# A change to a kernel

A Trainium2 kernel in raw Bass. Each change is traced through the code before it is run; then its result is given, and at the end why.

## The inputs

The reference program's inputs, by name, type and shape:

~~~text
L0_attn_x: float32 [4, 1024, 128]
L0_attn_ema_out: float32 [128]
L0_attn_logit_decay: float32 []
L0_attn_log_tau: float32 []
L0_attn_log_blend: float32 []
L0_attn_logit_blend_seq: float32 []
L0_ffn_router_W: float32 [128, 8]
L0_ffn_router_b: float32 [8]
L0_ffn_W1: float32 [8, 128, 512]
L0_ffn_b1: float32 [8, 512]
L0_ffn_W2: float32 [8, 512, 128]
L0_ffn_b2: float32 [8, 128]
L0_c: float32 [4, 128]
L0_wmod: float32 [128, 768]
~~~

## The kernel

This version passes the check below.

~~~python
import concourse.bass as bass
from concourse import mybir
from contextlib import ExitStack
f32, bf16, i32 = mybir.dt.float32, mybir.dt.bfloat16, mybir.dt.int32
ALU = mybir.AluOpType
ACT = mybir.ActivationFunctionType
AX = mybir.AxisListType
B, T, D = 4, 1024, 128
P = 128
NT = T // P
E, F = 8, 512
FC = F // P
TOKENS = B * T
TILES = (TOKENS + E * (P - 1)) // P
REGION = TOKENS + P
DUMMY = TILES - TOKENS // P
H2, X1, GG, TOK = 0, D, 2 * D, 3 * D
ROW = 3 * D + 4
LN_EPS = 1e-5
GELU_A = 0.044715
GELU_C = 0.7978845608028654
MASKED = -4.0
SLOTS = 6
SA, CA, GA, SB, CB, GB = range(6)
def wait_for(eng, sem, value):
    if not (isinstance(value, int) and value <= 0):
        eng.wait_ge(sem, value)
def build(nc, x_d, ema_d, decay_d, tau_d, blend_d, seq_d, rw_d, rb_d, w1_d, b1_d, w2_d, b2_d, c_d, wmod_d, out_d):
    ctx = ExitStack()
    with ctx:
        def sb(name, shape, dt=f32):
            return ctx.enter_context(nc.sbuf_tensor(name, shape, dt))
        def sem(name):
            return ctx.enter_context(nc.semaphore(name))
        rows_d = nc.dram_tensor("expert_rows", [E * REGION + DUMMY * P, ROW], f32, kind="Internal").ap()
        out_rows = out_d.rearrange("b t d -> (b t) d")
        ident = sb("ident", [P, P])
        ident_h = sb("ident_h", [P, P], bf16)
        mask_h = sb("mask_h", [P, P], bf16)
        before_h = sb("before_h", [P, P], bf16)
        ones_h = sb("ones_h", [P, P], bf16)
        ones = sb("ones", [P, P])
        minus_half = sb("minus_half", [P, NT])
        exp_less8 = sb("exp_less8", [P, NT, E])
        exp_base = sb("exp_base", [P, NT, E])
        row128 = sb("row128", [1, E, TOKENS // P])
        upto = sb("upto", [1, E, E])
        tile_no = sb("tile_no", [1, TILES, E])
        tok_no = sb("tok_no", [P, B * NT], i32)
        pad_row = sb("pad_row", [P, ROW])
        w1 = sb("w1", [P, E * F])
        w2 = sb("w2", [P, E * FC * D])
        b1 = sb("b1", [P, E * F])
        b2 = sb("b2", [P, E * D])
        rw = sb("rw", [P, E])
        rb = sb("rb", [P, E])
        wmod = sb("wmod", [P, 6 * D])
        mods = sb("mods", [P, B, 6, D])
        c4 = sb("c4", [B, D])
        sil = sb("sil", [P, 4, B])
        sil_b = sb("sil_b", [P, B, P])
        ema = sb("ema", [P, 4])
        scal = sb("scal", [P, 3])
        scal2 = sb("scal2", [P, 8])
        gsign = sb("gsign", [P, 2, D])
        gabs = sb("gabs", [P, 2, D])
        gmag = sb("gmag", [P, 2, D])
        xa = sb("xa", [P, NT, D])
        xr = sb("xr", [P, NT, D])
        st1 = sb("st1", [P, NT, 6])
        mv1 = sb("mv1", [P, NT, 2])
        var1 = sb("var1", [P, NT])
        rstd1 = sb("rstd1", [P, NT])
        nbias1 = sb("nbias1", [P, NT])
        xn1 = sb("xn1", [P, NT, D])
        hm1 = sb("hm1", [P, NT, D])
        h1 = sb("h1", [P, NT, D])
        sq = sb("sq", [P, NT, D])
        wg = sb("wg", [P, NT, D])
        th = sb("th", [P, NT, D])
        out2 = sb("out2", [P, NT, D])
        og = sb("og", [P, NT, D])
        junk = sb("junk", [P, NT, D])
        ss = sb("ss", [P, NT])
        ssc = sb("ssc", [P, NT])
        rn = sb("rn", [P, NT])
        on = sb("on", [P, NT, D])
        onT = sb("onT", [P, T])
        mx = sb("mx", [P, NT])
        fam1 = sb("fam1", [P, NT])
        fam = sb("fam", [P, NT])
        nov = sb("nov", [P, NT])
        gate = sb("gate", [P, NT])
        rows = sb("rows", [P, NT, ROW])
        st2 = sb("st2", [P, NT, 6])
        mv2 = sb("mv2", [P, NT, 2])
        var2 = sb("var2", [P, NT])
        rstd2 = sb("rstd2", [P, NT])
        nbias2 = sb("nbias2", [P, NT])
        xn2 = sb("xn2", [P, NT, D])
        hm2 = sb("hm2", [P, NT, D])
        h2T = sb("h2T", [P, T])
        lg = sb("lg", [P, NT, E])
        lmax = sb("lmax", [P, NT])
        lz = sb("lz", [P, NT, E])
        lexp = sb("lexp", [P, NT, E])
        lsum = sb("lsum", [P, NT])
        top = sb("top", [P, NT])
        cand = sb("cand", [P, NT, E])
        cmin = sb("cmin", [P, NT])
        hot = sb("hot", [P, NT, E], bf16)
        hot_new = sb("hot_new", [P, E])
        hot_sum = sb("hot_sum", [P, E], bf16)
        placed = sb("placed", [P, NT, E])
        placed2 = sb("placed2", [P, NT, E])
        posf = sb("posf", [P, NT])
        pos = sb("pos", [P, NT], i32)
        cnt = sb("cnt", [1, E])
        cmp1 = sb("cmp1", [1, E, TOKENS // P])
        ntile = sb("ntile", [1, E])
        cum = sb("cum", [1, E, E])
        tend = sb("tend", [1, E])
        past = sb("past", [1, TILES, E])
        past_n = sb("past_n", [1, TILES, E])
        ek = sb("ek", [1, TILES])
        skipped = sb("skipped", [1, TILES])
        rk = sb("rk", [1, TILES])
        rk2 = sb("rk2", [1, TILES])
        tile_exp = sb("tile_exp", [1, TILES], i32)
        tile_row = sb("tile_row", [1, TILES], i32)
        pad_at = sb("pad_at", [1, E], i32)
        tb = [sb(f"tb{s}", [P, ROW]) for s in range(SLOTS)]
        ob = [sb(f"ob{s}", [P, D]) for s in range(SLOTS)]
        h2s = [sb(f"h2s{s}", [P, P]) for s in range(2)]
        hid = [sb(f"hid{s}", [P, F]) for s in range(2)]
        hidT = [sb(f"hidT{s}", [P, F]) for s in range(2)]
        y1 = sb("y1", [P, D])
        y2 = sb("y2", [P, D])
        banks = ctx.enter_context(nc.psum_tensor("banks", [P, 8, 512], f32))
        p_turn = banks[:, 0:2, :].rearrange("p a n -> p (a n)")
        p_sim = [banks[:, 2:4, :].rearrange("p a n -> p (a n)"), banks[:, 4:6, :].rearrange("p a n -> p (a n)")]
        p_ema = banks[:, 6, 0:NT]
        p_logit = banks[:, 7, 0:NT * E].rearrange("p (t e) -> p t e", e=E)
        p_rank = banks[:, 7, NT * E:2 * NT * E].rearrange("p (t e) -> p t e", e=E)
        p_count = banks[:, 7, 0:E]
        p_h2T = [banks[:, a, 0:P] for a in (0, 1)]
        p_hid = [banks[:, a, :] for a in (2, 3)]
        p_hidT = [banks[:, a, :] for a in (4, 5)]
        p_y = [banks[:, a, 0:D] for a in (6, 7)]
        names = """ld_xa ld_xr ld_c ld_wmod ld_small ld_ema ld_w1 ld_w2 ld_b dummy_out pads_out rows_out
            pool_own consts ema_sq ema_ss ema_cl ema_rn ema_n c_T c_exp c_sil mod_ps mod_sb mods_ok scal_e scal_ok dve_prep
            bn1 mv1_d var1_d pw1 nb1 xn1_d hm1_d h1_d sq_d wg_d th_d out2_d og_d ss_d ssc_d pwn on_d
            tr1 onT_d ema_d2 sim_d mx_d fam1_d fam_d nov_d gate_d x1_d bn2 mv2_d var2_d pw2 nb2 xn2_d hm2_d h2_d
            tr2 h2T_d rt_d lg_d lmax_d lz_d lexp_d lsum_d top_d cand_d cmin_d hot_d rank_d hotn_d hots_d pl_d pl2_d posf_d pos_d
            gg_d tok_d cnt_d tab_own table_d
            t_h2T t_h2s t_hid t_hidb t_hidT t_hidr t_y t_y1 t_y2 t_fin put_turn""".split()
        S = {n: sem(n) for n in names}
        loaded = [sem(f"loaded{s}") for s in range(SLOTS)]
        stored = [sem(f"stored{s}") for s in range(SLOTS)]
        block = ctx.enter_context(nc.Block())
        def mod(b, which):
            return mods[:, b, which:which + 1, :].to_broadcast([P, NT, D]) if isinstance(b, int) else \
                mods[:, bass.ds(b, 1), which, :].to_broadcast([P, NT, D])
        def per_tile(col):
            return col.unsqueeze(2).to_broadcast([P, NT, D])
        def per_exp(col):
            return col.unsqueeze(2).to_broadcast([P, NT, E])
        def tile_at(i, j, d):
            q = 3 + j - d
            return 6 * i + q, q % SLOTS, i + q // SLOTS
        def steps(eng, step):
            for j in range(3, 6):
                step(-1, j)
            with eng.Fori(0, (TILES - 3) // SLOTS) as i:
                for j in range(SLOTS):
                    step(i, j)
            for j in range(3):
                step((TILES - 3) // SLOTS, j)
        def lives(i, j, d):
            n = tile_at(i, j, d)[0]
            return not isinstance(n, int) or 0 <= n < TILES
        def batches(eng, step):
            for b in range(B):
                step(b)
        def is_first(b):
            return isinstance(b, int) and b == 0
        def is_last(b):
            return isinstance(b, int) and b == B - 1
        @block.sync
        def _(sp):
            sp.dma_start(c4[:, :], c_d).then_inc(S["ld_c"], 16)
            sp.dma_start(xa[:, :, :], x_d[0].rearrange("(t p) d -> p t d", p=P)).then_inc(S["ld_xa"], 16)
            sp.dma_start(wmod[:, :], wmod_d).then_inc(S["ld_wmod"], 16)
            sp.dma_start(xr[:, :, :], x_d[0].rearrange("(t p) d -> p t d", p=P)).then_inc(S["ld_xr"], 16)
            sp.wait_ge(S["consts"], 1)
            sp.dma_start(rows_d[E * REGION:E * REGION + DUMMY * P, :].rearrange("(j p) c -> p j c", p=P),
                         pad_row[:, :].unsqueeze(1).to_broadcast([P, DUMMY, ROW])).then_inc(S["dummy_out"], 16)
            def step(b):
                src = x_d[b + 1] if isinstance(b, int) else x_d[bass.ds(b + 1, 1)].squeeze(0)
                src = src.rearrange("(t p) d -> p t d", p=P)
                sp.wait_ge(S["xn1_d"], 8 * b + 8)
                sp.dma_start(xa[:, :, :], src).then_inc(S["ld_xa"], 16)
                sp.wait_ge(S["x1_d"], 8 * b + 8)
                sp.dma_start(xr[:, :, :], src).then_inc(S["ld_xr"], 16)
            for b in range(B - 1):
                step(b)
            sp.wait_ge(S["table_d"], 1)
            for e in range(E):
                at = sp.value_load(pad_at[0:1, e:e + 1], min_val=0, max_val=E * REGION - P)
                sp.dma_start(rows_d[bass.ds(at, P), :], pad_row[:, :]).then_inc(S["pads_out"], 16)
            sp.wait_ge(S["rows_out"], 16 * B * NT)
            sp.wait_ge(S["pads_out"], 16 * E)
            sp.wait_ge(S["dummy_out"], 16)
            def load(n, slot, rnd):
                wait_for(sp, stored[slot], 16 * rnd if isinstance(rnd, int) and rnd <= 0 else rnd * 16)
                at = sp.value_load(tile_row[0:1, n:n + 1] if isinstance(n, int) else tile_row[0:1, bass.ds(n, 1)],
                                   min_val=0, max_val=E * REGION + (DUMMY - 1) * P)
                sp.dma_start(tb[slot][:, :], rows_d[bass.ds(at, P), :]).then_inc(loaded[slot], 16)
            steps(sp, lambda i, j: load(*tile_at(i, j, 0)) if lives(i, j, 0) else None)
            for slot in range(SLOTS):
                sp.wait_ge(stored[slot], 16 * ((TILES - 1 - slot) // SLOTS + 1))
        @block.gpsimd
        def _(pool):
            own = [0]
            def chain(ins):
                own[0] += 1
                ins.then_inc(S["pool_own"], 1)
                pool.wait_ge(S["pool_own"], own[0])
            chain(pool.memset(pad_row[:, :], 0.0))
            pool.memset(pad_row[:, TOK:TOK + 1].bitcast(i32), 1 << 20).then_inc(S["consts"], 1)
            pool.memset(minus_half[:, :], -0.5)
            chain(pool.memset(ones[:, :], 1.0))
            chain(pool.memset(ident[:, :], 0.0))
            pool.affine_select(out=ident[:, :], in_=ident[:, :], compare_op=ALU.not_equal, fill=1.0, base=0,
                               pattern=[[-1, P]], channel_multiplier=1).then_inc(S["consts"], 1)
            chain(pool.memset(ident_h[:, :], 0.0))
            chain(pool.memset(mask_h[:, :], 0.0))
            chain(pool.memset(before_h[:, :], 1.0))
            chain(pool.memset(ones_h[:, :], 1.0))
            pool.affine_select(out=ident_h[:, :], in_=ident_h[:, :], compare_op=ALU.not_equal, fill=1.0, base=0,
                               pattern=[[-1, P]], channel_multiplier=1).then_inc(S["consts"], 1)
            pool.affine_select(out=mask_h[:, :], in_=mask_h[:, :], compare_op=ALU.is_gt, fill=MASKED, base=0,
                               pattern=[[-1, P]], channel_multiplier=1).then_inc(S["consts"], 1)
            pool.affine_select(out=before_h[:, :], in_=before_h[:, :], compare_op=ALU.is_gt, fill=0.0, base=0,
                               pattern=[[1, P]], channel_multiplier=-1).then_inc(S["consts"], 1)
            chain(pool.memset(hot_sum[:, :], 0.0))
            chain(pool.memset(rows[:, :, TOK + 1:ROW], 0.0))
            def pow_half(out, in_, done):
                pool.tensor_tensor(out, in_, minus_half[:, 0:in_.shape[1]], ALU.pow).then_inc(done, 1)
            pool.wait_ge(S["var1_d"], 1)
            pow_half(rstd1[:, :], var1[:, :], S["pw1"])
            pool.wait_ge(S["ema_cl"], 1)
            pow_half(ema[:, 3:4], ema[:, 2:3], S["ema_rn"])
            big = dict(channel_multiplier=0, base=0, allow_small_or_imprecise_dtypes=True)
            pool.iota(exp_less8[:, :, :], [[0, NT], [1, E]], **{**big, "base": -E}).then_inc(S["consts"], 1)
            pool.iota(exp_base[:, :, :], [[0, NT], [REGION, E]], **big).then_inc(S["consts"], 1)
            pool.iota(row128[:, :, :], [[0, E], [P, TOKENS // P]], **big).then_inc(S["consts"], 1)
            pool.iota(tile_no[:, :, :], [[1, TILES], [0, E]], **big).then_inc(S["consts"], 1)
            pool.iota(tok_no[:, :], [[P, B * NT]], base=0, channel_multiplier=1).then_inc(S["consts"], 1)
            chain(pool.memset(upto[:, :, :], 1.0))
            pool.affine_select(out=upto[:, :, :], in_=upto[:, :, :], compare_op=ALU.is_ge, fill=0.0, base=0,
                               pattern=[[1, E], [-1, E]], channel_multiplier=0).then_inc(S["consts"], 1)
            def shift1(b):
                pool.wait_ge(S["hm1_d"], b + 1)
                if not is_first(b):
                    pool.wait_ge(S["out2_d"], b)
                pool.tensor_tensor(h1[:, :, :], hm1[:, :, :], mod(b, SA), ALU.add).then_inc(S["h1_d"], 1)
            def scatter(b):
                pool.wait_ge(S["tok_d"], b + 1)
                pool.wait_ge(S["gg_d"], NT * b + NT)
                pool.wait_ge(S["h2_d"], b + 1)
                pool.wait_ge(S["pos_d"], b + 1)
                for t in range(NT):
                    pool.indirect_dma_start(rows_d[:, :], bass.IndirectOffsetOnAxis(ap=pos[:, t:t + 1], axis=0),
                                            rows[:, t, :], None).then_inc(S["rows_out"], 16)
            shift1(0)
            def step(b):
                pool.wait_ge(S["ssc_d"], b + 1)
                if not is_first(b):
                    pool.wait_ge(S["on_d"], b)
                pow_half(rn[:, :], ssc[:, :], S["pwn"])
                if not is_first(b):
                    pool.wait_ge(S["x1_d"], 8 * b)
                pool.tensor_tensor(og[:, :, :], out2[:, :, :], mod(b, GA), ALU.mult).then_inc(S["og_d"], 1)
                if not is_last(b):
                    pool.wait_ge(S["var1_d"], b + 2)
                    pool.wait_ge(S["xn1_d"], 8 * b + 8)
                    pow_half(rstd1[:, :], var1[:, :], S["pw1"])
                if not is_first(b):
                    scatter(b - 1)
                if not is_last(b):
                    shift1(b + 1)
                pool.wait_ge(S["var2_d"], b + 1)
                pow_half(rstd2[:, :], var2[:, :], S["pw2"])
                pool.wait_ge(S["hm2_d"], b + 1)
                pool.tensor_tensor(rows[:, :, H2:H2 + D], hm2[:, :, :], mod(b, SB), ALU.add).then_inc(S["h2_d"], 1)
            batches(pool, step)
            scatter(B - 1)
            last_row = pool.snap(TOKENS - 1)
            def put(i, j):
                if not lives(i, j, 3):
                    return
                n, slot, rnd = tile_at(i, j, 3)
                pool.wait_ge(S["t_fin"], n + 1)
                pool.sem_inc(S["put_turn"], 1)
                pool.indirect_dma_start(out_rows, bass.IndirectOffsetOnAxis(ap=tb[slot][:, TOK:TOK + 1].bitcast(i32), axis=0),
                                        ob[slot][:, :], None, bounds_check=last_row, oob_is_err=False)\
                    .then_inc(stored[slot], 16)
            steps(pool, put)
        @block.scalar
        def _(act):
            act.dma_start(scal[:, 0:1], tau_d.unsqueeze(0).to_broadcast([P, 1])).then_inc(S["ld_small"], 16)
            act.dma_start(scal[:, 1:2], blend_d.unsqueeze(0).to_broadcast([P, 1])).then_inc(S["ld_small"], 16)
            act.dma_start(scal[:, 2:3], seq_d.unsqueeze(0).to_broadcast([P, 1])).then_inc(S["ld_small"], 16)
            act.dma_start(ema[:, 0:1], ema_d.unsqueeze(1)).then_inc(S["ld_ema"], 16)
            act.dma_start(rw[:, :], rw_d).then_inc(S["ld_small"], 16)
            act.dma_start(rb[:, :], rb_d.unsqueeze(0).to_broadcast([P, E])).then_inc(S["ld_small"], 16)
            act.wait_ge(S["c_T"], 1)
            act.activation(sil[:, 0, :], banks[:, 7, 0:B], ACT.Exp, scale=-1.0).then_inc(S["c_exp"], 1)
            act.wait_ge(S["ld_small"], 80)
            act.activation(scal2[:, 0:1], scal[:, 0:1], ACT.Exp).then_inc(S["scal_e"], 1)
            act.activation(scal2[:, 1:3], scal[:, 1:3], ACT.Exp, scale=-1.0).then_inc(S["scal_e"], 1)
            def normed(b, src, out, rstd, nbias, ready, done, used):
                act.wait_ge(ready, b + 1)
                if not is_first(b):
                    act.wait_ge(used, b)
                for t in range(NT):
                    act.activation(out[:, t, :], src(t), ACT.Identity, bias=nbias[:, t:t + 1],
                                   scale=rstd[:, t:t + 1]).then_inc(done, 1)
            def normed1(b):
                normed(b, lambda t: xa[:, t, :], xn1, rstd1, nbias1, S["nb1"], S["xn1_d"], S["hm1_d"])
            def mods_out(b):
                act.wait_ge(S["mod_ps"], b + 1)
                act.activation(mods[:, b, :, :].rearrange("p a d -> p (a d)"), p_sim[b % 2][:, 0:6 * D], ACT.Copy)\
                   .then_inc(S["mod_sb"], 1)
            mods_out(0)
            normed1(0)
            for b in range(1, B):
                mods_out(b)
            act.dma_start(w1[:, :].rearrange("p (e f) -> p e f", e=E), w1_d.rearrange("e d f -> d e f")).then_inc(S["ld_w1"], 16)
            act.dma_start(w2[:, :].rearrange("p (e c d) -> p e c d", e=E, c=FC),
                          w2_d.rearrange("e (c p) d -> p e c d", p=P)).then_inc(S["ld_w2"], 16)
            act.dma_start(b1[:, :], b1_d.rearrange("e f -> (e f)").unsqueeze(0).to_broadcast([P, E * F])).then_inc(S["ld_b"], 16)
            act.dma_start(b2[:, :], b2_d.rearrange("e d -> (e d)").unsqueeze(0).to_broadcast([P, E * D])).then_inc(S["ld_b"], 16)
            def router_exp(b):
                act.wait_ge(S["lz_d"], b + 1)
                act.activation(lexp[:, :, :], lz[:, :, :], ACT.Exp).then_inc(S["lexp_d"], 1)
            def row_gates(b):
                act.wait_ge(S["top_d"], b + 1)
                src = mods[:, b, GB, :] if isinstance(b, int) else mods[:, bass.ds(b, 1), GB, :].squeeze(1)
                for t in range(NT):
                    act.activation(rows[:, t, GG:GG + D], src, ACT.Copy, scale=top[:, t:t + 1]).then_inc(S["gg_d"], 1)
                toks = tok_no[:, b * NT:b * NT + NT] if isinstance(b, int) else tok_no[:, bass.ds(b * NT, NT)]
                act.activation(rows[:, :, TOK:TOK + 1].bitcast(i32).squeeze(2), toks, ACT.Copy).then_inc(S["tok_d"], 1)
            def step(b):
                act.wait_ge(S["h1_d"], b + 1)
                if not is_first(b):
                    act.wait_ge(S["wg_d"], b)
                act.activation(sq[:, :, :], h1[:, :, :], ACT.Square).then_inc(S["sq_d"], 1)
                if not is_first(b):
                    router_exp(b - 1)
                act.wait_ge(S["wg_d"], b + 1)
                act.activation(th[:, :, :], wg[:, :, :], ACT.Tanh, scale=GELU_C * GELU_A).then_inc(S["th_d"], 1)
                act.wait_ge(S["out2_d"], b + 1)
                if not is_first(b):
                    act.wait_ge(S["ssc_d"], b)
                    act.wait_ge(S["ss_d"], 8 * b)
                for t in range(NT):
                    act.activation(junk[:, t, :], out2[:, t, :], ACT.Square, accum_out=ss[:, t:t + 1]).then_inc(S["ss_d"], 1)
                if not is_first(b):
                    row_gates(b - 1)
                for a in range(2):
                    act.wait_ge(S["tr1"], 2 * b + a + 1)
                    if a == 0 and not is_first(b):
                        act.wait_ge(S["sim_d"], 8 * b)
                    act.activation(onT[:, 512 * a:512 * a + 512], p_turn[:, 512 * a:512 * a + 512], ACT.Copy)\
                       .then_inc(S["onT_d"], 1)
                if not is_last(b):
                    normed1(b + 1)
                act.wait_ge(S["fam_d"], b + 1)
                act.activation(nov[:, :], fam[:, :], ACT.Exp, scale=scal2[:, 4:5]).then_inc(S["nov_d"], 1)
                normed(b, lambda t: rows[:, t, X1:X1 + D], xn2, rstd2, nbias2, S["nb2"], S["xn2_d"], S["hm2_d"])
                for a in range(2):
                    act.wait_ge(S["tr2"], 2 * b + a + 1)
                    if a == 0 and not is_first(b):
                        act.wait_ge(S["rt_d"], b)
                    act.activation(h2T[:, 512 * a:512 * a + 512], p_turn[:, 512 * a:512 * a + 512], ACT.Copy)\
                       .then_inc(S["h2T_d"], 1)
            act.wait_ge(S["scal_ok"], 1)
            batches(act, step)
            router_exp(B - 1)
            row_gates(B - 1)
            def tile_step(i, j):
                if lives(i, j, 0):
                    n, slot, _ = tile_at(i, j, 0)
                    act.wait_ge(S["t_h2T"], n + 1)
                    wait_for(act, S["t_hid"], n - 1)
                    act.activation(h2s[slot % 2][:, :], p_h2T[slot % 2], ACT.Copy).then_inc(S["t_h2s"], 1)
                if lives(i, j, 2):
                    n, slot, _ = tile_at(i, j, 2)
                    act.wait_ge(S["t_hidT"], n + 1)
                    wait_for(act, S["t_y"], n - 1)
                    act.activation(hidT[slot % 2][:, :], p_hidT[slot % 2], ACT.Relu).then_inc(S["t_hidr"], 1)
            steps(act, tile_step)
        @block.vector
        def _(dve):
            prep = [0]
            def chain(ins):
                prep[0] += 1
                ins.then_inc(S["dve_prep"], 1)
                dve.wait_ge(S["dve_prep"], prep[0])
            def stats(src, st, mv, var, done_bn, done_mv, done_var, b, used):
                for t in range(NT):
                    dve.bn_stats(st[:, t, :], src(t)).then_inc(done_bn, 1)
                dve.wait_ge(done_bn, 8 * b + 8)
                if not is_first(b):
                    dve.wait_ge(used, b)
                for t in range(NT):
                    dve.bn_aggr(mv[:, t, :], st[:, t, :]).then_inc(done_mv, 1)
                dve.wait_ge(done_mv, 8 * b + 8)
                dve.tensor_scalar(var[:, :], mv[:, :, 1], LN_EPS, None, ALU.add).then_inc(done_var, 1)
            def norm1(b):
                dve.wait_ge(S["ld_xa"], 16 * b + 16)
                stats(lambda t: xa[:, t, :], st1, mv1, var1, S["bn1"], S["mv1_d"], S["var1_d"], b, S["nb1"])
                dve.wait_ge(S["pw1"], b + 1)
                dve.scalar_tensor_tensor(nbias1[:, :], mv1[:, :, 0], -1.0, rstd1[:, :], ALU.mult, ALU.mult).then_inc(S["nb1"], 1)
            def scale1(b):
                dve.wait_ge(S["xn1_d"], 8 * b + 8)
                if not is_first(b):
                    dve.wait_ge(S["h1_d"], b)
                dve.tensor_tensor(hm1[:, :, :], xn1[:, :, :], mod(b, CA), ALU.mult).then_inc(S["hm1_d"], 1)
            def mods_fix(b):
                dve.wait_ge(S["mod_sb"], b + 1)
                c = mods[:, b, CA::3, :]
                g = mods[:, b, GA::3, :]
                dve.tensor_scalar(c, c, 1.0, None, ALU.add).then_inc(S["mods_ok"], 1)
                dve.tensor_scalar(gsign[:, :, :], g, 0.0, 2.0, ALU.is_ge, ALU.mult).then_inc(S["mods_ok"], 1)
                dve.scalar_tensor_tensor(gabs[:, :, :], g, -1.0, g, ALU.mult, ALU.max).then_inc(S["mods_ok"], 1)
                dve.wait_ge(S["mods_ok"], 6 * b + 3)
                dve.tensor_scalar(gmag[:, 0, :], gabs[:, 0, :], 0.25, 0.5, ALU.max, ALU.mult).then_inc(S["mods_ok"], 1)
                dve.tensor_scalar(gmag[:, 1, :], gabs[:, 1, :], 0.25, None, ALU.max).then_inc(S["mods_ok"], 1)
                dve.wait_ge(S["mods_ok"], 6 * b + 5)
                dve.scalar_tensor_tensor(g, gsign[:, :, :], -1.0, gmag[:, :, :], ALU.add, ALU.mult).then_inc(S["mods_ok"], 1)
                dve.wait_ge(S["mods_ok"], 6 * b + 6)
            dve.wait_ge(S["c_exp"], 1)
            chain(dve.tensor_scalar(sil[:, 1, :], sil[:, 0, :], 1.0, None, ALU.add))
            chain(dve.reciprocal(sil[:, 2, :], sil[:, 1, :]))
            chain(dve.tensor_tensor(sil[:, 3, :], sil[:, 2, :], banks[:, 7, 0:B], ALU.mult))
            dve.tensor_copy(sil_b[:, :, :], sil[:, 3, :].unsqueeze(2).to_broadcast([P, B, P])).then_inc(S["c_sil"], 1)
            norm1(0)
            dve.wait_ge(S["ld_ema"], 16)
            dve.tensor_tensor(ema[:, 1:2], ema[:, 0:1], ema[:, 0:1], ALU.mult).then_inc(S["ema_sq"], 1)
            mods_fix(0)
            scale1(0)
            dve.wait_ge(S["ema_ss"], 1)
            dve.tensor_scalar(ema[:, 2:3], banks[:, 6, 0:1], 1e-24, None, ALU.max).then_inc(S["ema_cl"], 1)
            for b in range(1, B):
                mods_fix(b)
            dve.wait_ge(S["scal_e"], 2)
            chain(dve.tensor_scalar(scal2[:, 4:5], scal2[:, 0:1], -1.0, None, ALU.mult))
            chain(dve.tensor_scalar(scal[:, 1:3], scal2[:, 1:3], 1.0, None, ALU.add))
            chain(dve.reciprocal(scal2[:, 5:7], scal[:, 1:3]))
            dve.tensor_scalar(scal[:, 1:3], scal2[:, 5:7], -1.0, 1.0, ALU.mult, ALU.add).then_inc(S["scal_ok"], 1)
            dve.wait_ge(S["ema_rn"], 1)
            dve.tensor_tensor(ema[:, 1:2], ema[:, 0:1], ema[:, 3:4], ALU.mult).then_inc(S["ema_n"], 1)
            alpha, w_seq, not_alpha, not_w = scal2[:, 5:6], scal2[:, 6:7], scal[:, 1:2], scal[:, 2:3]
            dve.wait_ge(S["scal_ok"], 1)
            dve.wait_ge(S["consts"], 11)
            def router_a(b):
                dve.wait_ge(S["rt_d"], b + 1)
                dve.tensor_tensor(lg[:, :, :], p_logit, rb[:, :].unsqueeze(1).to_broadcast([P, NT, E]), ALU.add)\
                   .then_inc(S["lg_d"], 1)
                dve.wait_ge(S["lg_d"], b + 1)
                dve.tensor_reduce(lmax[:, :], lg[:, :, :], AX.X, ALU.max).then_inc(S["lmax_d"], 1)
                dve.wait_ge(S["lmax_d"], b + 1)
                dve.tensor_tensor(lz[:, :, :], lg[:, :, :], per_exp(lmax[:, :]), ALU.subtract).then_inc(S["lz_d"], 1)
                dve.wait_ge(S["lz_d"], b + 1)
                dve.scalar_tensor_tensor(cand[:, :, :], lz[:, :, :], 0.0, exp_less8[:, :, :], ALU.is_equal, ALU.mult)\
                   .then_inc(S["cand_d"], 1)
                dve.wait_ge(S["cand_d"], b + 1)
                dve.tensor_reduce(cmin[:, :], cand[:, :, :], AX.X, ALU.min).then_inc(S["cmin_d"], 1)
                dve.wait_ge(S["cmin_d"], b + 1)
                dve.tensor_tensor(hot[:, :, :], exp_less8[:, :, :], per_exp(cmin[:, :]), ALU.is_equal).then_inc(S["hot_d"], 1)
            def router_b(b):
                dve.wait_ge(S["lexp_d"], b + 1)
                dve.tensor_reduce(lsum[:, :], lexp[:, :, :], AX.X, ALU.add).then_inc(S["lsum_d"], 1)
                dve.wait_ge(S["lsum_d"], b + 1)
                dve.reciprocal(top[:, :], lsum[:, :]).then_inc(S["top_d"], 1)
            def place(b):
                dve.wait_ge(S["rank_d"], b + 1)
                dve.tensor_tensor(placed[:, :, :], p_rank, exp_base[:, :, :], ALU.add).then_inc(S["pl_d"], 1)
                dve.tensor_reduce(hot_new[:, :], hot[:, :, :].rearrange("p t e -> p e t"), AX.X, ALU.add).then_inc(S["hotn_d"], 1)
                dve.wait_ge(S["pl_d"], b + 1)
                dve.tensor_tensor(placed2[:, :, :], placed[:, :, :], hot[:, :, :], ALU.mult).then_inc(S["pl2_d"], 1)
                dve.wait_ge(S["hotn_d"], b + 1)
                dve.tensor_tensor(hot_sum[:, :], hot_sum[:, :], hot_new[:, :], ALU.add).then_inc(S["hots_d"], 1)
                dve.wait_ge(S["pl2_d"], b + 1)
                dve.tensor_reduce(posf[:, :], placed2[:, :, :], AX.X, ALU.add).then_inc(S["posf_d"], 1)
                dve.wait_ge(S["posf_d"], b + 1)
                dve.tensor_copy(pos[:, :], posf[:, :]).then_inc(S["pos_d"], 1)
            def step(b):
                dve.wait_ge(S["sq_d"], b + 1)
                dve.scalar_tensor_tensor(wg[:, :, :], sq[:, :, :], 1.0 / GELU_A, h1[:, :, :], ALU.add, ALU.mult)\
                   .then_inc(S["wg_d"], 1)
                if not is_first(b):
                    router_a(b - 1)
                dve.wait_ge(S["th_d"], b + 1)
                if not is_first(b):
                    dve.wait_ge(S["og_d"], b)
                dve.scalar_tensor_tensor(out2[:, :, :], th[:, :, :], 1.0, h1[:, :, :], ALU.add, ALU.mult)\
                   .then_inc(S["out2_d"], 1)
                if not is_first(b):
                    router_b(b - 1)
                dve.wait_ge(S["ss_d"], 8 * b + 8)
                dve.tensor_scalar(ssc[:, :], ss[:, :], 4e-24, None, ALU.max).then_inc(S["ssc_d"], 1)
                if not is_first(b):
                    place(b - 1)
                if not is_last(b):
                    dve.wait_ge(S["ld_xa"], 16 * b + 32)
                    stats(lambda t: xa[:, t, :], st1, mv1, var1, S["bn1"], S["mv1_d"], S["var1_d"], b + 1, S["nb1"])
                dve.wait_ge(S["pwn"], b + 1)
                if not is_first(b):
                    dve.wait_ge(S["tr1"], 2 * b)
                dve.tensor_tensor(on[:, :, :], out2[:, :, :], per_tile(rn[:, :]), ALU.mult).then_inc(S["on_d"], 1)
                if not is_last(b):
                    dve.wait_ge(S["pw1"], b + 2)
                    dve.scalar_tensor_tensor(nbias1[:, :], mv1[:, :, 0], -1.0, rstd1[:, :], ALU.mult, ALU.mult)\
                       .then_inc(S["nb1"], 1)
                for t in range(NT):
                    dve.wait_ge(S["sim_d"], 8 * b + t + 1)
                    dve.tensor_reduce(mx[:, t:t + 1], p_sim[t % 2][:, 0:(t + 1) * P], AX.X, ALU.max).then_inc(S["mx_d"], 1)
                    if t == 3 and not is_last(b):
                        scale1(b + 1)
                dve.wait_ge(S["ema_d2"], b + 1)
                dve.wait_ge(S["mx_d"], 9 * b + 8)
                dve.tensor_copy(mx[0:1, 0:1], p_ema[0:1, 0:1]).then_inc(S["mx_d"], 1)
                dve.tensor_scalar(fam1[:, :], p_ema, not_w, None, ALU.mult).then_inc(S["fam1_d"], 1)
                dve.wait_ge(S["fam1_d"], b + 1)
                dve.wait_ge(S["mx_d"], 9 * b + 9)
                dve.scalar_tensor_tensor(fam[:, :], mx[:, :], w_seq, fam1[:, :], ALU.mult, ALU.add).then_inc(S["fam_d"], 1)
                dve.wait_ge(S["nov_d"], b + 1)
                dve.tensor_scalar(gate[:, :], nov[:, :], alpha, not_alpha, ALU.mult, ALU.add).then_inc(S["gate_d"], 1)
                dve.wait_ge(S["gate_d"], b + 1)
                dve.wait_ge(S["og_d"], b + 1)
                dve.wait_ge(S["ld_xr"], 16 * b + 16)
                if not is_first(b):
                    dve.wait_ge(S["rows_out"], 16 * NT * b)
                for t in range(NT):
                    dve.scalar_tensor_tensor(rows[:, t, X1:X1 + D], og[:, t, :], gate[:, t:t + 1], xr[:, t, :],
                                             ALU.mult, ALU.add).then_inc(S["x1_d"], 1)
                dve.wait_ge(S["x1_d"], 8 * b + 8)
                stats(lambda t: rows[:, t, X1:X1 + D], st2, mv2, var2, S["bn2"], S["mv2_d"], S["var2_d"], b, S["nb2"])
                dve.wait_ge(S["pw2"], b + 1)
                dve.scalar_tensor_tensor(nbias2[:, :], mv2[:, :, 0], -1.0, rstd2[:, :], ALU.mult, ALU.mult).then_inc(S["nb2"], 1)
                dve.wait_ge(S["xn2_d"], 8 * b + 8)
                dve.tensor_tensor(hm2[:, :, :], xn2[:, :, :], mod(b, CB), ALU.mult).then_inc(S["hm2_d"], 1)
            batches(dve, step)
            router_a(B - 1)
            router_b(B - 1)
            place(B - 1)
            own = [0]
            def tab(ins):
                own[0] += 1
                ins.then_inc(S["tab_own"], 1)
                dve.wait_ge(S["tab_own"], own[0])
            dve.wait_ge(S["cnt_d"], 1)
            tab(dve.tensor_copy(cnt[:, :], p_count[0:1, :]))
            tab(dve.tensor_tensor(cmp1[:, :, :], cnt[:, :].unsqueeze(2).to_broadcast([1, E, TOKENS // P]), row128[:, :, :], ALU.is_gt))
            tab(dve.tensor_reduce(ntile[:, :], cmp1[:, :, :], AX.X, ALU.add))
            tab(dve.tensor_tensor(cum[:, :, :], upto[:, :, :], ntile[:, :].unsqueeze(1).to_broadcast([1, E, E]), ALU.mult))
            tab(dve.tensor_reduce(tend[:, :], cum[:, :, :], AX.X, ALU.add))
            tab(dve.tensor_tensor(past[:, :, :], tile_no[:, :, :], tend[:, :].unsqueeze(1).to_broadcast([1, TILES, E]), ALU.is_ge))
            tab(dve.tensor_reduce(ek[:, :], past[:, :, :], AX.X, ALU.add))
            tab(dve.tensor_tensor(past_n[:, :, :], past[:, :, :], ntile[:, :].unsqueeze(1).to_broadcast([1, TILES, E]), ALU.mult))
            tab(dve.tensor_reduce(skipped[:, :], past_n[:, :, :], AX.X, ALU.add))
            tab(dve.tensor_tensor(rk[:, :], tile_no[:, :, 0], skipped[:, :], ALU.subtract))
            tab(dve.tensor_scalar(rk2[:, :], rk[:, :], float(P), None, ALU.mult))
            tab(dve.scalar_tensor_tensor(tile_row[:, :], ek[:, :], float(REGION), rk2[:, :], ALU.mult, ALU.add))
            tab(dve.tensor_scalar(tile_exp[:, :], ek[:, :], float(E - 1), None, ALU.min))
            dve.tensor_tensor(pad_at[:, :], cnt[:, :], exp_base[0:1, 0, :], ALU.add).then_inc(S["table_d"], 1)
            dve.wait_ge(S["table_d"], 1)
            dve.wait_ge(S["ld_b"], 32)
            def expert(n):
                return dve.value_load(tile_exp[0:1, n:n + 1] if isinstance(n, int) else tile_exp[0:1, bass.ds(n, 1)],
                                      min_val=0, max_val=E - 1)
            def tile_step(i, j):
                if lives(i, j, 1):
                    n, slot, _ = tile_at(i, j, 1)
                    e = expert(n)
                    dve.wait_ge(S["t_hid"], n + 1)
                    wait_for(dve, S["t_hidT"], n - 1)
                    dve.tensor_tensor(hid[slot % 2][:, :], p_hid[slot % 2], b1[:, bass.ds(e * F, F)], ALU.add)\
                       .then_inc(S["t_hidb"], 1)
                if lives(i, j, 3):
                    n, slot, _ = tile_at(i, j, 3)
                    e = expert(n)
                    dve.wait_ge(S["t_y"], n + 1)
                    dve.tensor_tensor(y1[:, :], p_y[slot % 2], b2[:, bass.ds(e * D, D)], ALU.add).then_inc(S["t_y1"], 1)
                    dve.wait_ge(S["t_y1"], n + 1)
                    dve.tensor_tensor(y2[:, :], y1[:, :], tb[slot][:, GG:GG + D], ALU.mult).then_inc(S["t_y2"], 1)
                    dve.wait_ge(S["t_y2"], n + 1)
                    dve.tensor_tensor(ob[slot][:, :], y2[:, :], tb[slot][:, X1:X1 + D], ALU.add).then_inc(S["t_fin"], 1)
            steps(dve, tile_step)
        @block.tensor
        def _(pe):
            pe.wait_ge(S["consts"], 2)
            pe.wait_ge(S["ld_c"], 16)
            pe.transpose(banks[:, 7, 0:B], c4[:, :], ident[0:B, 0:B]).then_inc(S["c_T"], 1)
            pe.wait_ge(S["c_sil"], 1)
            pe.wait_ge(S["ld_wmod"], 16)
            for b in range(B):
                if b >= 2:
                    pe.wait_ge(S["mod_sb"], b - 1)
                pe.matmul(p_sim[b % 2][:, 0:512], sil_b[:, b, :], wmod[:, 0:512], start=True, stop=True)
                pe.matmul(p_sim[b % 2][:, 512:6 * D], sil_b[:, b, :], wmod[:, 512:6 * D], start=True, stop=True)\
                  .then_inc(S["mod_ps"], 1)
                if b == 0:
                    pe.wait_ge(S["ema_sq"], 1)
                    pe.matmul(banks[:, 6, 0:1], ones[:, :], ema[:, 1:2], start=True, stop=True).then_inc(S["ema_ss"], 1)
            pe.wait_ge(S["consts"], 5)
            pe.wait_ge(S["ema_n"], 1)
            pe.wait_ge(S["mod_sb"], B)
            pe.wait_ge(S["ld_small"], 80)
            def turn(src, b, done, free, extra=None):
                for t in range(NT):
                    if t % 4 == 0:
                        wait_for(pe, free, 2 * b + t // 4 + (0 if extra is None else extra))
                    ins = pe.transpose(p_turn[:, t * P:(t + 1) * P], src(t), ident[:, :])
                    if t % 4 == 3:
                        ins.then_inc(done, 1)
            def rank(b):
                pe.wait_ge(S["hot_d"], b + 1)
                pe.wait_ge(S["lg_d"], b + 1)
                if not is_first(b):
                    pe.wait_ge(S["hots_d"], b)
                pe.matmul(p_rank, before_h[:, :], hot[:, :, :], start=True, stop=False)
                for t in range(NT - 1):
                    n = NT - 1 - t
                    pe.matmul(p_rank[:, t + 1:NT, :], ones_h[:, :], hot[:, t:t + 1, :].to_broadcast([P, n, E]),
                              start=False, stop=False)
                pe.matmul(p_rank, ones_h[:, :], hot_sum[:, :].unsqueeze(1).to_broadcast([P, NT, E]),
                          start=False, stop=True).then_inc(S["rank_d"], 1)
            def step(b):
                if not is_first(b):
                    rank(b - 1)
                pe.wait_ge(S["on_d"], b + 1)
                for t in range(NT):
                    if t % 4 == 0 and not is_first(b):
                        pe.wait_ge(S["h2T_d"], 2 * (b - 1) + t // 4 + 1)
                    ins = pe.transpose(p_turn[:, t * P:(t + 1) * P], on[:, t, :], ident[:, :])
                    if t % 4 == 3:
                        ins.then_inc(S["tr1"], 1)
                for t in range(NT):
                    if t >= 2:
                        pe.wait_ge(S["mx_d"], 9 * b + t - 1)
                    elif not is_first(b):
                        pe.wait_ge(S["mx_d"], 9 * (b - 1) + 7 + t)
                    if t % 4 == 0:
                        pe.wait_ge(S["onT_d"], 2 * b + t // 4 + 1)
                    mine = onT[:, t * P:(t + 1) * P]
                    n = (t + 1) * P
                    for c in range(0, n, 512):
                        m = min(512, n - c)
                        last = c + m == n
                        ins = pe.matmul(p_sim[t % 2][:, c:c + m], mine, onT[:, c:c + m], start=True, stop=not last)
                        if last:
                            ins = pe.matmul(p_sim[t % 2][:, n - P:n], ident_h[:, :], mask_h[:, :], start=False, stop=True)
                    ins.then_inc(S["sim_d"], 1)
                if not is_first(b):
                    pe.wait_ge(S["fam_d"], b)
                for t in range(NT):
                    ins = pe.matmul(p_ema[:, t:t + 1], onT[:, t * P:(t + 1) * P], ema[:, 1:2], start=True, stop=True)
                ins.then_inc(S["ema_d2"], 1)
                pe.wait_ge(S["h2_d"], b + 1)
                for t in range(NT):
                    if t % 4 == 0:
                        pe.wait_ge(S["onT_d"], 2 * b + t // 4 + 1)
                    ins = pe.transpose(p_turn[:, t * P:(t + 1) * P], rows[:, t, H2:H2 + D], ident[:, :])
                    if t % 4 == 3:
                        ins.then_inc(S["tr2"], 1)
                if not is_first(b):
                    pe.wait_ge(S["pl_d"], b)
                for t in range(NT):
                    if t % 4 == 0:
                        pe.wait_ge(S["h2T_d"], 2 * b + t // 4 + 1)
                    ins = pe.matmul(p_logit[:, t, :], h2T[:, t * P:(t + 1) * P], rw[:, :], start=True, stop=True)
                ins.then_inc(S["rt_d"], 1)
            batches(pe, step)
            rank(B - 1)
            pe.wait_ge(S["pl_d"], B)
            pe.wait_ge(S["hots_d"], B)
            pe.matmul(p_count, ones_h[:, :], hot_sum[:, :], start=True, stop=True).then_inc(S["cnt_d"], 1)
            pe.wait_ge(S["table_d"], 1)
            pe.wait_ge(S["ld_w1"], 16)
            pe.wait_ge(S["ld_w2"], 16)
            def expert(n):
                return pe.value_load(tile_exp[0:1, n:n + 1] if isinstance(n, int) else tile_exp[0:1, bass.ds(n, 1)],
                                     min_val=0, max_val=E - 1)
            def tile_step(i, j):
                if lives(i, j, 0):
                    n, slot, rnd = tile_at(i, j, 0)
                    pe.wait_ge(loaded[slot], (rnd + 1) * 16)
                    wait_for(pe, S["t_h2s"], n - 1)
                    pe.transpose(p_h2T[slot % 2], tb[slot][:, H2:H2 + D], ident[:, :]).then_inc(S["t_h2T"], 1)
                if lives(i, j, 1):
                    n, slot, _ = tile_at(i, j, 1)
                    e = expert(n)
                    pe.wait_ge(S["t_h2s"], n + 1)
                    wait_for(pe, S["t_hidb"], n - 1)
                    pe.matmul(p_hid[slot % 2], h2s[slot % 2][:, :], w1[:, bass.ds(e * F, F)], start=True, stop=True)\
                      .then_inc(S["t_hid"], 1)
                if lives(i, j, 2):
                    n, slot, _ = tile_at(i, j, 2)
                    pe.wait_ge(S["t_hidb"], n + 1)
                    wait_for(pe, S["t_hidr"], n - 1)
                    for c in range(FC):
                        ins = pe.transpose(p_hidT[slot % 2][:, c * P:(c + 1) * P], hid[slot % 2][:, c * P:(c + 1) * P], ident[:, :])
                    ins.then_inc(S["t_hidT"], 1)
                if lives(i, j, 3):
                    n, slot, _ = tile_at(i, j, 3)
                    e = expert(n)
                    pe.wait_ge(S["t_hidr"], n + 1)
                    wait_for(pe, S["t_y1"], n)
                    for c in range(FC):
                        ins = pe.matmul(p_y[slot % 2], hidT[slot % 2][:, c * P:(c + 1) * P],
                                        w2[:, bass.ds(e * FC * D + c * D, D)], start=(c == 0), stop=(c == FC - 1))
                    ins.then_inc(S["t_y"], 1)
            steps(pe, tile_step)
_INS = ["L0_attn_x", "L0_attn_ema_out", "L0_attn_logit_decay", "L0_attn_log_tau", "L0_attn_log_blend",
        "L0_attn_logit_blend_seq", "L0_ffn_router_W", "L0_ffn_router_b", "L0_ffn_W1", "L0_ffn_b1", "L0_ffn_W2",
        "L0_ffn_b2", "L0_c", "L0_wmod"]
def kernel(**inputs):
    import numpy as np
    import concourse.bacc as bacc
    from concourse.bass_utils import run_bass_kernel_spmd as run
    nc = bacc.Bacc("TRN2", target_bir_lowering=False, num_devices=1)
    arrays, args = {}, []
    for name in _INS:
        a = np.ascontiguousarray(inputs[name])
        a = a.reshape(a.shape or (1,))
        arrays[f"in_{name}"] = a
        args.append(nc.dram_tensor(f"in_{name}", a.shape, mybir.dt.from_np(a.dtype), kind="ExternalInput").ap())
    args.append(nc.dram_tensor("out_x", (B, T, D), f32, kind="ExternalOutput").ap())
    build(nc, *args)
    return run(nc, [arrays], core_ids=[0]).results[0]["out_x"]
~~~

## The check

Each version is built for the chip and then run in the instruction-level simulator with its race detector on. The run must end, and the outputs must be finite and agree with the reference within bounds. A version can fail by a data race, a semaphore race, a deadlock, NaN or inf, wrong values, a read of memory that it has not written, or a refusal by the build. The simulator fills memory that was never written with NaN and refuses most reads of bytes that still belong to an earlier tile.

## Change 1, to the kernel above

~~~diff
--- before.py
+++ after.py
@@ -212,11 +212,17 @@
             sp.wait_ge(S["pads_out"], 16 * E)
             sp.wait_ge(S["dummy_out"], 16)
             def load(n, slot, rnd):
-                wait_for(sp, stored[slot], 16 * rnd if isinstance(rnd, int) and rnd <= 0 else rnd * 16)
+                wait_for(sp, stored[slot], rnd * 16)
                 at = sp.value_load(tile_row[0:1, n:n + 1] if isinstance(n, int) else tile_row[0:1, bass.ds(n, 1)],
                                    min_val=0, max_val=E * REGION + (DUMMY - 1) * P)
                 sp.dma_start(tb[slot][:, :], rows_d[bass.ds(at, P), :]).then_inc(loaded[slot], 16)
-            steps(sp, lambda i, j: load(*tile_at(i, j, 0)) if lives(i, j, 0) else None)
+            for slot in range(SLOTS):
+                load(slot, slot, 0)
+            with sp.Fori(1, TILES // SLOTS) as i:
+                for slot in range(SLOTS):
+                    load(i * SLOTS + slot, slot, i)
+            for n in range(TILES // SLOTS * SLOTS, TILES):
+                load(n, n % SLOTS, n // SLOTS)
             for slot in range(SLOTS):
                 sp.wait_ge(stored[slot], 16 * ((TILES - 1 - slot) // SLOTS + 1))
         @block.gpsimd
@@ -399,7 +405,6 @@
                 if lives(i, j, 2):
                     n, slot, _ = tile_at(i, j, 2)
                     act.wait_ge(S["t_hidT"], n + 1)
-                    wait_for(act, S["t_y"], n - 1)
                     act.activation(hidT[slot % 2][:, :], p_hidT[slot % 2], ACT.Relu).then_inc(S["t_hidr"], 1)
             steps(act, tile_step)
         @block.vector
@@ -712,7 +717,7 @@
                 if lives(i, j, 2):
                     n, slot, _ = tile_at(i, j, 2)
                     pe.wait_ge(S["t_hidb"], n + 1)
-                    wait_for(pe, S["t_hidr"], n - 1)
+                    wait_for(pe, S["t_hidr"], n)
                     for c in range(FC):
                         ins = pe.transpose(p_hidT[slot % 2][:, c * P:(c + 1) * P], hid[slot % 2][:, c * P:(c + 1) * P], ident[:, :])
                     ins.then_inc(S["t_hidT"], 1)
@@ -720,7 +725,6 @@
                     n, slot, _ = tile_at(i, j, 3)
                     e = expert(n)
                     pe.wait_ge(S["t_hidr"], n + 1)
-                    wait_for(pe, S["t_y1"], n)
                     for c in range(FC):
                         ins = pe.matmul(p_y[slot % 2], hidT[slot % 2][:, c * P:(c + 1) * P],
                                         w2[:, bass.ds(e * FC * D + c * D, D)], start=(c == 0), stop=(c == FC - 1))
~~~

### Trace

1. Hunks, in the diff's order.
   - SP `load`: the wait expression becomes `rnd * 16`. It touches `stored[slot]`.
   - SP loop: `steps(...)` is replaced by six plain loads, a `Fori(1, TILES // SLOTS)` and a tail. It touches `tile_row`, `tb[slot]`, `loaded[slot]` and `stored[slot]`.
   - ACT stage 2: `wait_for(act, S["t_y"], n - 1)` is removed before the write of `hidT[slot % 2]`.
   - PE stage 2: the wait on `t_hidr` rises from `n - 1` to `n`, before the transposes into `p_hidT` (banks 4 and 5).
   - PE stage 3: `wait_for(pe, S["t_y1"], n)` is removed before the matmuls into `p_y` (banks 6 and 7).

2. Constants. TOKENS = 4096, and TILES = (4096 + 8·127)//128 = 5112//128 = 39. `steps` runs j = 3..5 with i = -1, then i = 0..5 with j = 0..5, then i = 6 with j = 0..2. `tile_at(i, j, d)` gives n = 6i + 3 + j - d. At (-1, 3), d = 0 this is n = 0, slot 0, rnd 0. At (6, 2), d = 3 it is n = 38, slot 2.

3. SP loop: does it cover the same tiles? The six first loads give n = 0..5 with rnd 0. `Fori(1, 6)` gives i = 1..5, hence n = 6..35 with rnd i. The tail `range(36, 39)` gives n = 36, 37, 38 with slots 0, 1, 2 and rnd 6. All 39 tiles appear once, in order. The largest n in the loop is 35, within `tile_row`'s 39 entries.

4. SP waits: for rnd = 0, `wait_for` skips the wait. For n = 6 the wait is `stored[0] >= 16`, the put of tile 0; for n = 20 (i = 3, slot 2) it is `stored[2] >= 48`, the third put; for n = 38 it is `stored[2] >= 96`, the put of tile 32. One put per slot is in flight, since the next load of that slot waits for it, so each full 16 belongs to one DMA. `i * SLOTS + slot` and `i * 16` are register expressions of the kinds already used, `6 * i + q` and `rnd * 16`. The final waits ask for 16·7 for slots 0..2 and 16·6 for slots 3..5, matching 39 puts.

5. ACT stage 2: can Relu(n) overwrite `hidT[n % 2]` while y(n-2) still reads it? The remaining wait is `act.wait_ge(S["t_hidT"], n + 1)`, incremented by the last transpose of tile n. On PE, transposes(n) run one step after y(n-2), because stage 3 of a step handles the tile one below its stage 2. The Trainium skill's page "TensorE: Matmul & The Clock Gate" states that matmuls complete in program order and only weight loads are pulled ahead. A transpose is such a matmul. Completion of transposes(n) therefore implies completion of y(n-2). For n = 2, y(0) is issued at (0, 0) and transposes(2) at (0, 1); for n = 38, y(36) is at (6, 0) and transposes(38) at (6, 1). The removed wait was implied on every trip, epilogue included.

6. PE stage 2, tighter wait: does `t_hidr >= n` close a cycle? Relu(n-1) needs `t_hidT >= n`, incremented in the previous PE step. Ahead of it on ACT is the copy for tile n+1, which needs `t_h2T >= n + 2` and `t_hid >= n`, both from earlier PE steps. For n = 1, Relu(0) sits behind the copy of tile 2, whose transpose PE issued in step (-1, 5) together with transposes(0). For n = 38, ACT's copy stage for tile 39 is not live and Relu(37) needs `t_hidT >= 38`. No cycle forms. Bank reuse in 4 and 5 is guarded more tightly than before.

7. PE stage 3: y(n) overwrites `p_y[slot % 2]`, last written by y(n-2) and read by DVE in `dve.tensor_tensor(y1[:, :], p_y[slot % 2], ...)`. What now puts y1(n-2) before y(n)? The only direct wait left is `pe.wait_ge(S["t_hidr"], n + 1)`, an ACT event that itself waits only for PE. The indirect path is stage 2 of the same step, for tile n+1: `pe.wait_ge(S["t_hidb"], n + 2)`.

8. Middle trip, n = 20: stage 2 handles tile 21 and waits `t_hidb >= 22`, the bias add of tile 21. On DVE, a step does stage 1 for tile m and stage 3 for tile m - 2. The bias add of tile 21 comes in the step that then handles y1(19), so y1(18) lies in the previous step, and DVE passed `dve.wait_ge(S["t_y1"], 19)` before it. Hence y1(18) is complete before y(20) and bank 6 is safe. For n = 2 the bias add of tile 3 follows y1(0), so that trip holds as well.

9. Last trips. n = 37 is handled at (6, 1): stage 2 is tile 38, live, waiting `t_hidb >= 39`. The bias add of tile 38 follows y1(35), and that closes bank 7. n = 38 is handled at (6, 2): stage 2 would be tile 39, and `lives` returns false because 39 < 39 fails. Stages 1 and 0 (tiles 40 and 41) are dead too. So y(38) has only `t_hidr >= 39`.

10. Does anything earlier imply y1(36)? The highest `t_hidb` wait PE ever passes is 39, at (6, 1). On DVE the bias add of tile 38 is at (6, 0), and y1(36) is issued after it in that same step. The increment of `t_hidb` to 39 says nothing about y1(36).

11. Other paths to y(38): Relu(38) waits for `t_hidT >= 39`, and transposes(38) wait for `t_hidb >= 39` and `t_hidr >= 38`; neither includes y1(36). The last `loaded` wait on PE is for tile 38, tied to the put of tile 32. The `value_load` of `tile_exp` carries no wait.

12. So y(38) (slot 2, `p_y[0]`, bank 6) and y1(36) (slot 0, `p_y[0]`, bank 6, same 128 columns) are unordered. PE may write with `start=True` while DVE reads. The Trainium skill's PSUM page calls two engines on one bank × quadrant at once a collision and wants semaphore guards by bank. The removed `t_y1 >= 38` included y1(36). Between y(36) and y(38), PE does four transposes and four matmuls and awaits a Relu, so DVE will often have read in time and the values may be right, but that is timing rather than an order.

13. Weighing: the SP rewrite, the removed `t_y` wait and the tighter `t_hidr` wait all close. What bank reuse needs of the removed `t_y1` wait, y1(n-2), is implied by `t_hidb` for n up to 37 and by nothing for n = 38. The missing order exists on every run, since TILES is fixed. The forecast is a reported race on PSUM bank 6 between the last tile's output matmul and DVE's read for tile 36, ahead of any wrong value.

Verdict before the run: it fails with a data race (chance of passing: 7 in 100).

### Result

The version failed with a data race.

~~~text
PsumBankConflict: PSUM bank conflict (core 0): PE WRITE(banks) and the earlier DVE READ(banks) both use PSUM bank 6, partitions 0-31, and nothing orders them: the earlier instruction is DVE instruction #501 and engine PE is only synchronized with DVE instructions through #500.
Prior Instruction I-2002 : DVE TensorTensor out=[dt.float32@y1_set:[[128, 128], [1, 128]]] in=[dt.float32@banks_set+3072:[[4096, 128], [1, 128]], dt.float32@b2_set:R[DVE_tmp_2007][[1024, 128], [1, 128]]] op=AluOpType.add  update:S[t_y1]++1
Current Instruction I-3054 :  PE Matmult out=[dt.float32@banks_set+3072:[[4096, 128], [1, 128]]] in=[dt.float32@w2_set:R[PE_tmp_3052][[4096, 128], [1, 128]], dt.float32@hidT0_set:[[512, 128], [1, 128]]] start_tensor_calc=True stop_tensor_calc=False tile_size=(128, 128) tile_position=(0, 0) 
~~~

## Trying a fix

Steps 9 to 12 found this. I-3054 is y(38)'s first matmul into bank 6; I-2002, DVE #501, is y1(36)'s read. PE's knowledge stops at #500, tile 38's bias add. The deleted `t_y1` wait must return; count `n` also never goes below zero at the loop's first tile.

~~~diff
--- before.py
+++ after.py
@@ -726,4 +726,5 @@
                     e = expert(n)
                     pe.wait_ge(S["t_hidr"], n + 1)
+                    wait_for(pe, S["t_y1"], n)
                     for c in range(FC):
                         ins = pe.matmul(p_y[slot % 2], hidT[slot % 2][:, c * P:(c + 1) * P],
~~~

For tile 38 the wait asks for 38 increments of `t_y1`, which include y1(36) and y1(37), so bank 6 is free. Neither read needs y(38), so no cycle forms, also beside the tighter `t_hidr` wait. The SP loop and the removed `t_y` wait stay and rest on the trace's steps 3 to 5; the failing run had already reached the last tile. The remaining risk is a hidden fault in the final puts. Chance of passing: 95 in 100.

The patched version passed the check.

The pass confirms that the restored wait orders y(38) after y1(36); the patched version was not run on a chip. It cures the fault with more order than needed: `n - 1` at tile 38 alone would do, while count `n` also waits for y1(n-1) and holds on every trip. It gives up that part of the change. The hunks that stay passed only together, so none is proven alone.

## Why change 1 failed

The rule comes from the message and the code: another engine's read of a PSUM bank must be ordered before the next write to the same partitions of that bank. Before the change, `wait_for(pe, S["t_y1"], n)` gave that order on every trip, the drained one at (6, 2) included.

The PSUM page calls such an overlap a `PSUM_COLLISION` with mostly wrong reads, so a chip would be harmed if DVE ran late (not run).

The trace in hindsight. The forecast was right. Steps 9 to 11 decided it and hold: stage 2 is dead at (6, 2), and `t_hidb` at 39 does not cover y1(36). The message confirms step 12, that bank 6 is left unordered. The pass of the patched version, which keeps the SP loop, the dropped `t_y` wait and the tighter `t_hidr` wait, agrees with steps 3 to 6 under the checker. It does not test step 8, since its loop trips carry the `t_y1` wait again.

To carry over. When a wait is removed from a software pipeline because another stage's wait implies it, check the drained last steps, where that stage is no longer live, tile by tile.
